# Multi-head attention with output projection, residual and pooled channel gate

A Trainium2 kernel in raw Bass, and a series of changes to it. Each change is traced through the code, then its result is given.

The kernel runs 16 batch items, each as 8 heads of 16 steps, where one step covers 128 keys against half of the 1024 queries. The sync queue moves data, the tensor engine forms projections, scores and value sums in PSUM, and the scalar engine takes exponentials of scores whose row maximum was subtracted through an extra matmul row. Operands are split into a high and a low float32r part; gpsimd and the vector engine share the low parts of the exponentials by step number. Small rings (`p_raw`, `p_hi`, `p_lo`, three score banks) carry the steps, and work for neighbouring heads and batches is interleaved at fixed places by `beside` and `seam`. Ordering between engines is by explicit semaphores, whose awaited counts after set-up are computed from batch, head and step indices.

## The inputs

The reference program's inputs, by name, type and shape:

~~~text
x: float32 [16, 512, 32, 32]
L0_conv_W_qkv: float32 [512, 1536]
L0_conv_b_qkv: float32 [1536]
L0_conv_W_out: float32 [512, 512]
L0_conv_b_out: float32 [512]
L1_conv_w_guide: float32 [128, 512]
L1_conv_w_fuse: float32 [512, 128]
L1_conv_bn_gamma: float32 [512]
L1_conv_bn_beta: float32 [512]
L1_conv_bn_mean: float32 [512]
L1_conv_bn_var: float32 [512]
~~~

## The kernel

This version passes the check below.

~~~python
from contextlib import ExitStack
import concourse.bass as bass
from concourse import mybir
P = 128
F32 = mybir.dt.float32
F32R = mybir.dt.float32r
ALU = mybir.AluOpType
ACT = mybir.ActivationFunctionType
AX_X = mybir.AxisListType.X
BATCH, C, TOK = 16, 512, 1024
HEADS, DK, RED = 8, 64, 128
CK = C // P
HALF = TOK // 2
KT = TOK // P
PAIRS = HEADS // 2
UNITS = 2 * KT
STEPS = HEADS * UNITS
QKV = 3 * DK
VW = DK + 1
LAG = 2
SCORE_BANKS, HI_BUFS, LO_BUFS, RAW_BUFS = 3, 3, 2, 2
SCALE = DK ** -0.5
BN_EPS = 1e-5
QK_AT = {0: 0, 3: 1}
MAX_AT = {6: 0, 7: 1, 8: 2, 9: 3, 11: 4, 12: 5, 13: 6, 14: 7}
SHIFT1_AT, SHIFT0_AT = 1, 11
OUT_AT = {4: (0, 0), 5: (0, 1), 6: (0, 2), 7: (0, 3), 12: (1, 0), 13: (1, 1), 14: (1, 2), 15: (1, 3)}
POOL_LO = (7, 9, 12, 14)
DEN_AT, RCP_AT, NORM_AT, RES_AT = (10, 2), (12, 4), (15, 7), (0, 8)
X_AT = {6: (5, 8, 11, 14), 7: (1, 4, 7, 10)}
SEAM = [("qk", 0), ("v", 0), ("qk", 1), ("v", 1), ("out", 0, 0), ("v", 2), ("out", 0, 1), ("max", 0),
        ("v", 3), ("out", 0, 2), ("out", 0, 3), ("max", 1), ("v", 4), ("out", 1, 0), ("max", 2),
        ("out", 1, 1), ("v", 5), ("out", 1, 2), ("max", 3), ("out", 1, 3), ("v", 6), ("max", 4),
        ("gate1",), ("v", 7), ("max", 5), ("gate2",), ("max", 6), ("shift",), ("max", 7)]
def seam(ends, begins):
    return [i for i in SEAM if (ends if i[0] in ("out", "gate1", "gate2") else begins)]
def beside(h, u):
    items = []
    if u in QK_AT and h + 1 < HEADS:
        items.append(("qk", h + 1, QK_AT[u]))
    if u == SHIFT1_AT:
        items.append(("shift", h, 1))
    if u in OUT_AT and h % 2 == 0 and h > 0:
        items.append(("out", h // 2 - 1, *OUT_AT[u]))
    if u in MAX_AT and h + 1 < HEADS:
        items.append(("max", h + 1, MAX_AT[u]))
    if u == SHIFT0_AT and h + 1 < HEADS:
        items.append(("shift", h + 1, 0))
    return items
def lo_done(g):
    pool = g % UNITS in POOL_LO
    return pool, sum((i % UNITS in POOL_LO) == pool for i in range(g + 1))
LO_POOL = HEADS * len(POOL_LO)
LO_DVE = STEPS - LO_POOL
def attention_block_kernel(nc, x, w_qkv, b_qkv, w_out, b_out, w_guide, w_fuse, gamma, beta, mean, var, out):
    x_v = x.rearrange("b (k p) h w -> b p k (h w)", p=P)
    out_v = out.rearrange("b (k p) h w -> b p k (h w)", p=P)
    wq_v = w_qkv.rearrange("(k p) n -> p k n", p=P)
    with ExitStack() as ctx:
        def sb(name, shape, dt=F32):
            return ctx.enter_context(nc.sbuf_tensor(name, shape, dt))
        def sem(name):
            return ctx.enter_context(nc.semaphore(name))
        wqkv_hi = sb("wqkv_hi", [P, CK, 3 * C], F32R)
        wqkv_lo = sb("wqkv_lo", [P, CK, 3 * C], F32R)
        wout_hi = sb("wout_hi", [P, PAIRS, C], F32R)
        wout_lo = sb("wout_lo", [P, PAIRS, C], F32R)
        x_hi = sb("x_hi", [P, CK, TOK], F32R)
        x_lo = sb("x_lo", [P, CK, TOK], F32R)
        x_raw = sb("x_raw", [P, HALF])
        v_hi = sb("v_hi", [P, KT, HEADS * VW], F32R)
        v_lo = sb("v_lo", [P, KT, HEADS * VW], F32R)
        q_both = sb("q_both", [P, 2, TOK], F32R)
        k_twice = sb("k_twice", [P, 2, TOK], F32R)
        k_low = sb("k_low", [P, 2, TOK], F32R)
        q_shift = sb("q_shift", [P, 2, HALF], F32R)
        p_raw = sb("p_raw", [P, RAW_BUFS, HALF])
        p_hi = sb("p_hi", [P, HI_BUFS, HALF], F32R)
        p_lo = sb("p_lo", [P, LO_BUFS, HALF], F32R)
        acc = sb("acc", [P, CK, TOK])
        res_hi = sb("res_hi", [P, TOK], F32R)
        res_lo = sb("res_lo", [P, TOK], F32R)
        den_rows = sb("den_rows", [32, HALF])
        res = sb("res", [P, 2, HALF])
        den_sp = sb("den_sp", [P, HALF // P])
        rcp_sp = sb("rcp_sp", [P, HALF // P])
        top = sb("top", [P, 2, KT])
        top_row = sb("top_row", [4, 2, P], F32R)
        ident = sb("ident", [P, P])
        guide_t = sb("guide_t", [P, CK, RED])
        fuse_t = sb("fuse_t", [P, C])
        b_qk = sb("b_qk", [P, HEADS])
        b_v = sb("b_v", [P, PAIRS])
        b_res = sb("b_res", [P, CK])
        bn = sb("bn", [P, 4, CK])
        bn_scale = sb("bn_scale", [P, CK])
        bn_shift = sb("bn_shift", [P, CK])
        tmp = sb("tmp", [P, 4, CK])
        sums = sb("sums", [P, CK, 2])
        avg = sb("avg", [P, CK])
        y1 = sb("y1", [P, 1])
        y2 = sb("y2", [P, 4, CK])
        rcp_dram = nc.dram_tensor("rcp_dram", [2, HALF], F32, kind="Internal").ap()
        ps_s = ctx.enter_context(nc.psum_tensor("ps_s", [P, SCORE_BANKS, HALF], F32))
        ps_o = ctx.enter_context(nc.psum_tensor("ps_o", [P, 2, HALF], F32))
        ps_m = ctx.enter_context(nc.psum_tensor("ps_m", [P, 2, HALF], F32))
        ps_p = ctx.enter_context(nc.psum_tensor("ps_p", [P, HALF], F32))
        w_loaded = sem("w_loaded")
        w_hi_done = sem("w_hi_done")
        w_lo_done = sem("w_lo_done")
        vec_loaded = sem("vec_loaded")
        consts_done = sem("consts_done")
        tr_ps = sem("tr_ps")
        tr_done = sem("tr_done")
        b_ps = sem("b_ps")
        b_done = sem("b_done")
        std_in = sem("std_in")
        std_done = sem("std_done")
        set_chain = sem("set_chain")
        x_loaded = sem("x_loaded")
        x_hi_done = sem("x_hi_done")
        x_lo_done = sem("x_lo_done")
        acc_loaded = sem("acc_loaded")
        qk_ps = sem("qk_ps")
        v_ps = sem("v_ps")
        max_ps = sem("max_ps")
        shift_ps = sem("shift_ps")
        score_ps = sem("score_ps")
        pv_ps = sem("pv_ps")
        out_ps = sem("out_ps")
        gate1_ps = sem("gate1_ps")
        gate2_ps = sem("gate2_ps")
        qk_hi_done = sem("qk_hi_done")
        v_hi_done = sem("v_hi_done")
        top_row_done = sem("top_row_done")
        p_hi_done = sem("p_hi_done")
        p_raw_done = sem("p_raw_done")
        den_done = sem("den_done")
        res_hi_done = sem("res_hi_done")
        y_done = sem("y_done")
        qk_lo_done = sem("qk_lo_done")
        v_lo_done = sem("v_lo_done")
        max_done = sem("max_done")
        p_lo_dve = sem("p_lo_dve")
        rcp_done = sem("rcp_done")
        norm_done = sem("norm_done")
        out_done = sem("out_done")
        avg_done = sem("avg_done")
        y1_done = sem("y1_done")
        y2_done = sem("y2_done")
        gate_chain = sem("gate_chain")
        p_lo_pool = sem("p_lo_pool")
        res_lo_done = sem("res_lo_done")
        shift_in = [sem("shift_in0"), sem("shift_in1")]
        den_spread = sem("den_spread")
        rcp_out = sem("rcp_out")
        rcp_in = sem("rcp_in")
        stored = sem("stored")
        half_cols = [slice(0, HALF), slice(HALF, TOK)]
        def rows(h):
            return slice(DK * (h % 2), DK * (h % 2) + DK)
        def last(n, m=1):
            return lambda b, i: b * (n * m) + (i + 1) * m
        n_qk = n_shift = n_head_half = last(2 * HEADS)
        n_pair_half = last(2 * PAIRS)
        n_v = last(KT)
        n_max = last(HEADS * KT)
        n_step = last(STEPS)
        n_out = last(PAIRS * 2 * CK)
        n_one = last(1)
        n_x = last(2 * CK)
        n_x_dma = last(2 * CK, 16)
        n_shift_dma = last(HEADS, 32)
        n_head_half_dma = last(2 * HEADS, 16)
        out_i = lambda p, half, m: (p * 2 + half) * CK + m
        block = ctx.enter_context(nc.Block())
        @block.sync
        def _(sp):
            flat = acc[:].rearrange("p k n -> p (k n)")
            def load_first_x(j):
                if j:
                    sp.wait_ge(x_lo_done, j)
                sp.dma_start(x_raw[:, :], x_v[0][:, j // 2, half_cols[j % 2]]).then_inc(x_loaded, 16)
            for part in range(2):
                if part:
                    sp.wait_ge(w_lo_done, 1)
                sp.dma_start(flat[:, 0:2 * 3 * C].rearrange("p (k n) -> p k n", k=2),
                             wq_v[:, 2 * part:2 * part + 2, :]).then_inc(w_loaded, 16)
                load_first_x(part)
                if part == 0:
                    sp.dma_start(bn[:, 0, :], gamma.rearrange("(k p) -> p k", p=P),
                                 allow_slow_non_contiguous=True).then_inc(vec_loaded, 16)
                    sp.dma_start(bn[:, 1, :], beta.rearrange("(k p) -> p k", p=P),
                                 allow_slow_non_contiguous=True).then_inc(vec_loaded, 16)
                    sp.dma_start(bn[:, 2, :], mean.rearrange("(k p) -> p k", p=P),
                                 allow_slow_non_contiguous=True).then_inc(vec_loaded, 16)
                    sp.dma_start(bn[:, 3, :], var.rearrange("(k p) -> p k", p=P),
                                 allow_slow_non_contiguous=True).then_inc(vec_loaded, 16)
                    sp.dma_start(tmp[:, 3, :], b_out.rearrange("(k p) -> p k", p=P),
                                 allow_slow_non_contiguous=True).then_inc(vec_loaded, 16)
                    sp.dma_start(b_qk[:, :], b_qkv.rearrange("(h j) -> j h", j=QKV)[0:P, :],
                                 allow_slow_non_contiguous=True).then_inc(vec_loaded, 16)
                    by_pair = b_qkv.rearrange("(q t j) -> t j q", t=2, j=QKV)
                    for t in range(2):
                        sp.dma_start(b_v[rows(t), :], by_pair[t, P:QKV, :],
                                 allow_slow_non_contiguous=True).then_inc(vec_loaded, 16)
            sp.wait_ge(w_lo_done, 2)
            sp.dma_start(flat[:, 0:PAIRS * C].rearrange("p (q n) -> p q n", q=PAIRS),
                         w_out.rearrange("(q p) n -> p q n", p=P)).then_inc(w_loaded, 16)
            sp.dma_start(flat[:, 2048:2560], w_guide).then_inc(w_loaded, 16)
            sp.dma_start(flat[:, 2560:3072].rearrange("p (k r) -> p k r", k=CK),
                         w_fuse.rearrange("(k p) r -> p k r", p=P)).then_inc(w_loaded, 16)
            def load_x(b, j):
                sp.wait_ge(x_lo_done, n_x(b, j - 1) if j else n_x(b - 1, 2 * CK - 1))
                sp.dma_start(x_raw[:, :], x_v[b][:, j // 2, half_cols[j % 2]]).then_inc(x_loaded, 16)
            def shift_operand(b, h, half):
                sp.wait_ge(top_row_done, n_shift(b, 2 * h + half))
                sp.dma_start(q_shift[0:DK, half, :].bitcast(F32),
                             q_both[0:DK, h % 2, half_cols[half]].bitcast(F32)).then_inc(shift_in[half], 16)
                sp.dma_start(q_shift[DK:DK + 1, half, :].bitcast(F32),
                             top_row[:, half, :].bitcast(F32)).then_inc(shift_in[half], 16)
            def spread_den(b, h, half):
                i = 2 * h + half
                sp.wait_ge(den_done, n_head_half(b, i))
                row = 0 if h % 2 == 0 else 31
                sp.dma_start(den_sp[:, :], den_rows[row:row + 1, :]).then_inc(den_spread, 16)
            def spread_rcp(b, h, half):
                i = 2 * h + half
                sp.wait_ge(rcp_done, n_head_half(b, i))
                sp.dma_start(rcp_dram[half].rearrange("(p a) -> p a", p=P), rcp_sp[:, :]).then_inc(rcp_out, 16)
                sp.wait_ge(rcp_out, n_head_half_dma(b, i))
                sp.dma_start(res[rows(h), half, :], rcp_dram[half].partition_broadcast(DK)).then_inc(rcp_in, 16)
            def attention(b, has_next):
                chunk = 0
                for h in range(HEADS):
                    for u in range(UNITS):
                        for item in beside(h, u):
                            if item[0] == "shift":
                                shift_operand(b, item[1], item[2])
                        if u == DEN_AT[0]:
                            spread_den(b, h, 0)
                        if u == DEN_AT[1] and h:
                            spread_den(b, h - 1, 1)
                        if u == RCP_AT[0]:
                            spread_rcp(b, h, 0)
                        if u == RCP_AT[1] and h:
                            spread_rcp(b, h - 1, 1)
                        if has_next and h in X_AT and u + 2 in X_AT[h]:
                            load_x(b + 1, chunk)
                            chunk += 1
                        if has_next and h == HEADS - 2 and u == UNITS - 1:
                            load_x(b + 1, chunk)
                            chunk += 1
            def end(b, has_next, items):
                spread_den(b, HEADS - 1, 1)
                spread_rcp(b, HEADS - 1, 1)
                for item in items:
                    if item[0] == "shift":
                        shift_operand(b + 1, 0, 0)
                for m in range(CK):
                    sp.wait_ge(y_done, b * CK + m + 1)
                    sp.dma_start(out_v[b][:, m, :], acc[:, m, :]).then_inc(stored, 16)
                sp.wait_ge(stored, b * (CK * 16) + CK * 16)
                if has_next:
                    sp.dma_start(acc[:, :, :], x_v[b + 1]).then_inc(acc_loaded, 16)
            for j in range(2, 2 * CK):
                load_first_x(j)
            sp.wait_ge(w_lo_done, 3)
            sp.wait_ge(tr_ps, 2)
            sp.wait_ge(b_ps, 1)
            sp.dma_start(acc[:, :, :], x_v[0]).then_inc(acc_loaded, 16)
            shift_operand(0, 0, 0)
            with sp.Fori(0, BATCH - 1) as b:
                attention(b, True)
                end(b, True, seam(True, True))
            attention(BATCH - 1, False)
            end(BATCH - 1, False, seam(True, False))
        @block.gpsimd
        def _(pool):
            nc.gpsimd.memset(ident[:, :], 0.0).then_inc(consts_done, 1)
            nc.gpsimd.memset(v_hi[:, :, :].bitcast(F32), 1.0).then_inc(consts_done, 1)
            nc.gpsimd.memset(v_lo[:, :, :].bitcast(F32), 0.0).then_inc(consts_done, 1)
            pool.wait_ge(consts_done, 3)
            nc.gpsimd.memset(k_low[DK:P, :, :].bitcast(F32), 1.0).then_inc(consts_done, 1)
            pool.wait_ge(consts_done, 4)
            nc.gpsimd.affine_select(out=ident[:, :], in_=ident[:, :], compare_op=ALU.not_equal, fill=1.0,
                                    base=0, pattern=[[-1, P]], channel_multiplier=1).then_inc(consts_done, 1)
            def split_x(b, j):
                pool.wait_ge(x_hi_done, n_x(b, j))
                cols = (slice(None), j // 2, half_cols[j % 2])
                nc.gpsimd.tensor_tensor(out=x_lo[cols], in0=x_raw[:, :], in1=x_hi[cols].bitcast(F32),
                                        op=ALU.subtract).then_inc(x_lo_done, 1)
            def split_res(b, p, half):
                pool.wait_ge(res_hi_done, n_pair_half(b, 2 * p + half))
                nc.gpsimd.tensor_tensor(out=res_lo[:, half_cols[half]], in0=res[:, half, :],
                                        in1=res_hi[:, half_cols[half]].bitcast(F32),
                                        op=ALU.subtract).then_inc(res_lo_done, 1)
            def attention(b, has_next):
                chunk = 0
                for g in range(STEPS):
                    h, u = divmod(g, UNITS)
                    if lo_done(g)[0]:
                        pool.wait_ge(p_raw_done, n_step(b, g))
                        pool.wait_ge(pv_ps, n_step(b, g - LO_BUFS))
                        nc.gpsimd.tensor_tensor(out=p_lo[:, g % LO_BUFS, :], in0=p_raw[:, g % RAW_BUFS, :],
                                                in1=p_hi[:, g % HI_BUFS, :].bitcast(F32),
                                                op=ALU.subtract).then_inc(p_lo_pool, 1)
                    if h and h % 2 == 0 and u in RES_AT:
                        split_res(b, h // 2 - 1, RES_AT.index(u))
                    if has_next and h in X_AT and u in X_AT[h]:
                        split_x(b + 1, chunk)
                        chunk += 1
            def end(b):
                split_res(b, PAIRS - 1, 0)
                split_res(b, PAIRS - 1, 1)
            for j in range(2 * CK):
                split_x(0, j)
            with pool.Fori(0, BATCH - 1) as b:
                attention(b, True)
                end(b)
            attention(BATCH - 1, False)
            end(BATCH - 1)
        @block.scalar
        def _(act):
            flat = acc[:].rearrange("p k n -> p (k n)")
            act.wait_ge(std_in, 1)
            nc.scalar.activation(tmp[:, 1, :], tmp[:, 0, :], ACT.Sqrt).then_inc(std_done, 1)
            def split_x(b, j):
                act.wait_ge(x_loaded, n_x_dma(b, j))
                nc.scalar.activation(x_hi[:, j // 2, half_cols[j % 2]], x_raw[:, :],
                                     ACT.Copy).then_inc(x_hi_done, 1)
            def qk(b, h, half):
                act.wait_ge(qk_ps, n_qk(b, 2 * h + half))
                cols = (h % 2, half_cols[half])
                nc.scalar.activation(q_both[(slice(0, DK), *cols)], ps_p[0:DK, :], ACT.Identity,
                                     bias=b_qk[0:DK, h:h + 1])
                nc.scalar.activation(k_twice[(slice(DK, P), *cols)], ps_p[DK:P, :], ACT.Identity,
                                     bias=b_qk[DK:P, h:h + 1])
                nc.scalar.activation(k_twice[(slice(0, DK), *cols)], ps_p[DK:P, :], ACT.Identity,
                                     bias=b_qk[DK:P, h:h + 1]).then_inc(qk_hi_done, 1)
            def v(b, kt):
                act.wait_ge(v_ps, n_v(b, kt))
                nc.scalar.activation(v_hi[:, kt, :].rearrange("p (h j) -> p h j", j=VW)[:, :, 0:DK],
                                     ps_s[:, kt % SCORE_BANKS, :].rearrange("p (h j) -> p h j", j=DK),
                                     ACT.Copy).then_inc(v_hi_done, 1)
            def shift(b, h, half):
                act.wait_ge(shift_ps, n_shift(b, 2 * h + half))
                if h:
                    act.wait_ge(shift_in[half], n_shift_dma(b, h - 1))
                nc.scalar.activation(top_row[:, half, :], ps_p[0:4, 0:P], ACT.Copy,
                                     scale=-1.0).then_inc(top_row_done, 1)
            def den(b, h, half):
                i = 2 * h + half
                act.wait_ge(pv_ps, n_step(b, h * UNITS + half * KT + KT - 1))
                if i:
                    act.wait_ge(den_spread, n_head_half_dma(b, i - 1))
                at = DK if h % 2 == 0 else DK - 32
                nc.scalar.activation(den_rows[:, :], ps_o[at:at + 32, half, :], ACT.Copy).then_inc(den_done, 1)
            def split_res(b, p, half):
                act.wait_ge(norm_done, n_head_half(b, 2 * (2 * p + 1) + half))
                if p:
                    act.wait_ge(out_ps, n_out(b, out_i(p - 1, half, CK - 1)))
                nc.scalar.activation(res_hi[:, half_cols[half]], res[:, half, :],
                                     ACT.Copy).then_inc(res_hi_done, 1)
            def attention(b, has_next):
                chunk = 0
                for g in range(STEPS):
                    h, u = divmod(g, UNITS)
                    act.wait_ge(score_ps, n_step(b, g))
                    if g >= HI_BUFS:
                        act.wait_ge(pv_ps, n_step(b, g - HI_BUFS))
                    nc.scalar.activation(p_hi[:, g % HI_BUFS, :], ps_s[:, g % SCORE_BANKS, :], ACT.Exp,
                                         scale=SCALE).then_inc(p_hi_done, 1)
                    if g >= RAW_BUFS:
                        by_pool, n = lo_done(g - RAW_BUFS)
                        if by_pool:
                            act.wait_ge(p_lo_pool, b * LO_POOL + n)
                        else:
                            act.wait_ge(p_lo_dve, b * LO_DVE + n)
                    nc.scalar.activation(p_raw[:, g % RAW_BUFS, :], ps_s[:, g % SCORE_BANKS, :], ACT.Exp,
                                         scale=SCALE).then_inc(p_raw_done, 1)
                    for item in beside(h, u):
                        if item[0] == "qk":
                            qk(b, item[1], item[2])
                        if item[0] == "shift":
                            shift(b, item[1], item[2])
                    if u == DEN_AT[0]:
                        den(b, h, 0)
                    if u == DEN_AT[1] and h:
                        den(b, h - 1, 1)
                    if u in RES_AT and h and h % 2 == 0:
                        split_res(b, h // 2 - 1, RES_AT.index(u))
                    if has_next and h in X_AT and u in X_AT[h]:
                        if chunk == 0:
                            act.wait_ge(qk_ps, n_qk(b, 2 * HEADS - 1))
                        split_x(b + 1, chunk)
                        chunk += 1
            def between(b, nb, items):
                for item in items:
                    if item[0] == "qk":
                        qk(nb, 0, item[1])
                    if item[0] == "v":
                        v(nb, item[1])
                    if item[0] == "shift":
                        shift(nb, 0, 0)
                    if item == ("out", 0, 0):
                        split_res(b, PAIRS - 1, 0)
                    if item == ("out", 1, 0):
                        split_res(b, PAIRS - 1, 1)
            def gate(b):
                act.wait_ge(y2_done, n_one(b, 0))
                for m in range(CK):
                    nc.scalar.activation(acc[:, m, :], acc[:, m, :], ACT.Identity,
                                         bias=y2[:, 3, m:m + 1]).then_inc(y_done, 1)
            for part in range(2):
                act.wait_ge(w_loaded, 16 * (part + 1))
                nc.scalar.activation(wqkv_hi[:, 2 * part:2 * part + 2, :].rearrange("p k n -> p (k n)"),
                                     flat[:, 0:2 * 3 * C], ACT.Copy).then_inc(w_hi_done, 1)
                split_x(0, part)
            act.wait_ge(w_loaded, 16 * 5)
            nc.scalar.activation(wout_hi[:, :, :].rearrange("p q n -> p (q n)"), flat[:, 0:PAIRS * C],
                                 ACT.Copy).then_inc(w_hi_done, 1)
            for j in range(2, 2 * CK):
                split_x(0, j)
            act.wait_ge(vec_loaded, 16 * 8)
            act.wait_ge(consts_done, 4)
            between(0, 0, seam(False, True))
            with act.Fori(0, BATCH - 1) as b:
                attention(b, True)
                den(b, HEADS - 1, 1)
                between(b, b + 1, seam(True, True))
                gate(b)
            attention(BATCH - 1, False)
            den(BATCH - 1, HEADS - 1, 1)
            between(BATCH - 1, BATCH, seam(True, False))
            gate(BATCH - 1)
        @block.vector
        def _(dve):
            flat = acc[:].rearrange("p k n -> p (k n)")
            chained = [0]
            def link(ins):
                chained[0] += 1
                ins.then_inc(set_chain, 1)
                dve.wait_ge(set_chain, chained[0])
            dve.wait_ge(vec_loaded, 16 * 8)
            nc.vector.tensor_scalar(tmp[:, 0, :], bn[:, 3, :], BN_EPS, None, ALU.add).then_inc(std_in, 1)
            dve.wait_ge(std_done, 1)
            link(nc.vector.reciprocal(tmp[:, 2, :], tmp[:, 1, :]))
            link(nc.vector.tensor_tensor(out=tmp[:, 1, :], in0=tmp[:, 2, :], in1=tmp[:, 2, :], op=ALU.mult))
            link(nc.vector.tensor_tensor(out=tmp[:, 1, :], in0=tmp[:, 1, :], in1=tmp[:, 0, :], op=ALU.mult))
            link(nc.vector.tensor_scalar(tmp[:, 1, :], tmp[:, 1, :], -0.5, 1.5, ALU.mult, ALU.add))
            link(nc.vector.tensor_tensor(out=tmp[:, 2, :], in0=tmp[:, 2, :], in1=tmp[:, 1, :], op=ALU.mult))
            link(nc.vector.tensor_tensor(out=bn_scale[:, :], in0=tmp[:, 2, :], in1=bn[:, 0, :], op=ALU.mult))
            link(nc.vector.tensor_tensor(out=tmp[:, 1, :], in0=bn_scale[:, :], in1=bn[:, 2, :], op=ALU.mult))
            link(nc.vector.tensor_tensor(out=bn_shift[:, :], in0=bn[:, 1, :], in1=tmp[:, 1, :], op=ALU.subtract))
            for part in range(2):
                dve.wait_ge(w_hi_done, part + 1)
                nc.vector.tensor_tensor(out=wqkv_lo[:, 2 * part:2 * part + 2, :].rearrange("p k n -> p (k n)"),
                                        in0=flat[:, 0:2 * 3 * C],
                                        in1=wqkv_hi[:, 2 * part:2 * part + 2, :].rearrange("p k n -> p (k n)").bitcast(F32),
                                        op=ALU.subtract).then_inc(w_lo_done, 1)
            dve.wait_ge(w_hi_done, 3)
            nc.vector.tensor_tensor(out=wout_lo[:, :, :].rearrange("p q n -> p (q n)"), in0=flat[:, 0:PAIRS * C],
                                    in1=wout_hi[:, :, :].rearrange("p q n -> p (q n)").bitcast(F32),
                                    op=ALU.subtract).then_inc(w_lo_done, 1)
            dve.wait_ge(tr_ps, 2)
            nc.vector.tensor_copy(guide_t[:, :, :].rearrange("p k r -> p (k r)"), ps_m[:, 0, :]).then_inc(tr_done, 1)
            nc.vector.tensor_copy(fuse_t[:, :], ps_m[:, 1, :]).then_inc(tr_done, 1)
            dve.wait_ge(b_ps, 1)
            nc.vector.tensor_tensor(out=b_res[:, :], in0=ps_p[:, 0:CK], in1=tmp[:, 3, :],
                                    op=ALU.add).then_inc(b_done, 1)
            def qk(b, h, half):
                dve.wait_ge(qk_hi_done, n_qk(b, 2 * h + half))
                cols = (h % 2, half_cols[half])
                nc.vector.scalar_tensor_tensor(out=q_both[(slice(DK, P), *cols)], in0=ps_p[0:DK, :],
                                               scalar=b_qk[0:DK, h:h + 1],
                                               in1=q_both[(slice(0, DK), *cols)].bitcast(F32),
                                               op0=ALU.add, op1=ALU.subtract)
                nc.vector.scalar_tensor_tensor(out=k_low[(slice(0, DK), *cols)], in0=ps_p[DK:P, :],
                                               scalar=b_qk[DK:P, h:h + 1],
                                               in1=k_twice[(slice(DK, P), *cols)].bitcast(F32),
                                               op0=ALU.add, op1=ALU.subtract).then_inc(qk_lo_done, 1)
            def v(b, kt):
                dve.wait_ge(v_hi_done, n_v(b, kt))
                cols = [t[:, kt, :].rearrange("p (h j) -> p h j", j=VW)[:, :, 0:DK] for t in (v_lo, v_hi)]
                nc.vector.tensor_tensor(out=cols[0],
                                        in0=ps_s[:, kt % SCORE_BANKS, :].rearrange("p (h j) -> p h j", j=DK),
                                        in1=cols[1].bitcast(F32), op=ALU.subtract).then_inc(v_lo_done, 1)
            def row_max(b, h, qt):
                dve.wait_ge(max_ps, n_max(b, h * KT + qt))
                nc.vector.tensor_reduce(out=top[:, h % 2, qt:qt + 1], in_=ps_m[:, :, :].rearrange("p a n -> p (a n)"),
                                        op=ALU.max, axis=AX_X).then_inc(max_done, 1)
            def out_add(b, p, half, m):
                i = out_i(p, half, m)
                dve.wait_ge(out_ps, n_out(b, i))
                if p == 0:
                    dve.wait_ge(acc_loaded, b * 16 + 16)
                else:
                    dve.wait_ge(out_done, n_out(b, i - 2 * CK))
                to = acc[:, m, half_cols[half]]
                if p < PAIRS - 1:
                    nc.vector.tensor_tensor(out=to, in0=ps_p[:, :], in1=to, op=ALU.add).then_inc(out_done, 1)
                else:
                    nc.vector.scalar_tensor_tensor(out=to, in0=ps_p[:, :], scalar=1.0, in1=to, op0=ALU.mult,
                                                   op1=ALU.add, accum_out=sums[:, m, half:half + 1]).then_inc(out_done, 1)
            def reciprocal(b, h, half):
                dve.wait_ge(den_spread, n_head_half_dma(b, 2 * h + half))
                nc.vector.reciprocal(rcp_sp[:, :], den_sp[:, :]).then_inc(rcp_done, 1)
            def normalise(b, h, half):
                dve.wait_ge(rcp_in, n_head_half_dma(b, 2 * h + half))
                nc.vector.tensor_tensor(out=res[rows(h), half, :], in0=ps_o[rows(h), half, :],
                                        in1=res[rows(h), half, :], op=ALU.mult).then_inc(norm_done, 1)
            def attention(b):
                for g in range(STEPS):
                    h, u = divmod(g, UNITS)
                    by_pool, n = lo_done(g)
                    if not by_pool:
                        dve.wait_ge(p_raw_done, n_step(b, g))
                        if g >= LO_BUFS:
                            dve.wait_ge(pv_ps, n_step(b, g - LO_BUFS))
                        nc.vector.tensor_tensor(out=p_lo[:, g % LO_BUFS, :], in0=p_raw[:, g % RAW_BUFS, :],
                                                in1=p_hi[:, g % HI_BUFS, :].bitcast(F32),
                                                op=ALU.subtract).then_inc(p_lo_dve, 1)
                    for item in beside(h, u):
                        if item[0] == "qk":
                            qk(b, item[1], item[2])
                        if item[0] == "max":
                            row_max(b, item[1], item[2])
                        if item[0] == "out":
                            out_add(b, *item[1:])
                    if u == RCP_AT[0]:
                        reciprocal(b, h, 0)
                    if u == RCP_AT[1] and h:
                        reciprocal(b, h - 1, 1)
                    if u == NORM_AT[0]:
                        normalise(b, h, 0)
                    if u == NORM_AT[1] and h:
                        normalise(b, h - 1, 1)
            gate_links = 5
            def between(b, nb, items):
                links = [0]
                def chain(ins):
                    links[0] += 1
                    ins.then_inc(gate_chain, 1)
                    dve.wait_ge(gate_chain, b * gate_links + links[0])
                for item in items:
                    if item[0] == "qk":
                        qk(nb, 0, item[1])
                    if item[0] == "v":
                        v(nb, item[1])
                    if item[0] == "max":
                        row_max(nb, 0, item[1])
                    if item == ("out", 0, 1):
                        reciprocal(b, HEADS - 1, 1)
                    if item == ("out", 1, 0):
                        normalise(b, HEADS - 1, 1)
                    if item[0] == "out":
                        out_add(b, PAIRS - 1, item[1], item[2])
                    if item == ("out", 1, CK - 1):
                        dve.wait_ge(out_done, n_out(b, out_i(PAIRS - 1, 1, CK - 1)))
                        chain(nc.vector.tensor_tensor(out=y2[:, 0, :], in0=sums[:, :, 0], in1=sums[:, :, 1], op=ALU.add))
                        nc.vector.scalar_tensor_tensor(out=avg[:, :], in0=y2[:, 0, :], scalar=1.0 / TOK, in1=b_res[:, :],
                                                       op0=ALU.mult, op1=ALU.add).then_inc(avg_done, 1)
                    if item[0] == "gate1":
                        dve.wait_ge(gate1_ps, n_one(b, 0))
                        nc.vector.tensor_scalar(y1[:, :], ps_p[:, 0:1], 0.0, 6.0, ALU.max, ALU.min).then_inc(y1_done, 1)
                    if item[0] == "gate2":
                        dve.wait_ge(gate2_ps, n_one(b, 0))
                        chain(nc.vector.tensor_tensor(out=y2[:, 1, :], in0=ps_p[:, 0:CK], in1=bn_scale[:, :], op=ALU.mult))
                        chain(nc.vector.tensor_tensor(out=y2[:, 2, :], in0=y2[:, 1, :], in1=bn_shift[:, :], op=ALU.add))
                        chain(nc.vector.tensor_scalar(y2[:, 1, :], y2[:, 2, :], 0.0, 6.0, ALU.max, ALU.min))
                        chain(nc.vector.tensor_tensor(out=y2[:, 2, :], in0=y2[:, 1, :], in1=b_res[:, :], op=ALU.add))
                        nc.vector.tensor_copy(y2[:, 3, :], y2[:, 2, :]).then_inc(y2_done, 1)
            dve.wait_ge(consts_done, 4)
            between(0, 0, seam(False, True))
            with dve.Fori(0, BATCH - 1) as b:
                attention(b)
                between(b, b + 1, seam(True, True))
            attention(BATCH - 1)
            between(BATCH - 1, BATCH, seam(True, False))
        @block.tensor
        def _(pe):
            flat = acc[:].rearrange("p k n -> p (k n)")
            mm = nc.tensor.matmul
            pe.wait_ge(consts_done, 5)
            pe.wait_ge(w_loaded, 16 * 5)
            pe.wait_ge(vec_loaded, 16 * 8)
            for k in range(CK):
                done = nc.tensor.transpose(ps_m[:, 0, k * P:(k + 1) * P], flat[:, 2048 + k * P:2048 + (k + 1) * P], ident[:, :])
            done.then_inc(tr_ps, 1)
            for k in range(CK):
                done = nc.tensor.transpose(ps_m[:, 1, k * P:(k + 1) * P], flat[:, 2560 + k * P:2560 + (k + 1) * P], ident[:, :])
            done.then_inc(tr_ps, 1)
            for m in range(CK):
                for q in range(PAIRS):
                    done = mm(ps_p[:, m:m + 1], flat[:, q * C + m * P:q * C + (m + 1) * P], b_v[:, q:q + 1],
                              start=(q == 0), stop=(q == PAIRS - 1))
            done.then_inc(b_ps, 1)
            def split3(to, pairs):
                n = 3 * len(pairs)
                i = 0
                for a_hi, a_lo, b_hi, b_lo in pairs:
                    for a, c in ((a_hi, b_hi), (a_hi, b_lo), (a_lo, b_hi)):
                        done = mm(to, a, c, start=(i == 0), stop=(i == n - 1))
                        i += 1
                return done
            def qk(b, h, half, free):
                free()
                if h == 0:
                    pe.wait_ge(x_lo_done, n_x(b, 2 * CK - 1))
                w, t = slice(h * QKV, h * QKV + P), half_cols[half]
                split3(ps_p[:, :], [(wqkv_hi[:, k, w], wqkv_lo[:, k, w], x_hi[:, k, t], x_lo[:, k, t])
                                    for k in range(CK)]).then_inc(qk_ps, 1)
            def v(b, kt):
                if kt >= SCORE_BANKS:
                    pe.wait_ge(v_lo_done, n_v(b, kt - SCORE_BANKS))
                t = slice(kt * P, (kt + 1) * P)
                w_v = [w[:, :, :].rearrange("p k (h j) -> p k h j", j=QKV)[:, :, :, P:QKV] for w in (wqkv_hi, wqkv_lo)]
                split3(ps_s[:, kt % SCORE_BANKS, :], [(x_hi[:, k, t], x_lo[:, k, t], w_v[0][:, k], w_v[1][:, k])
                                                      for k in range(CK)]).then_inc(v_ps, 1)
            def row_max(b, h, qt):
                if qt == 0:
                    pe.wait_ge(qk_lo_done, n_qk(b, 2 * h + 1))
                if qt or h:
                    pe.wait_ge(max_done, n_max(b, h * KT + qt - 1))
                for kh in range(2):
                    done = mm(ps_m[:, kh, :], q_both[:, h % 2, qt * P:(qt + 1) * P],
                              k_twice[:, h % 2, half_cols[kh]], start=True, stop=True)
                done.then_inc(max_ps, 1)
            def shift(b, h, half, free):
                free()
                pe.wait_ge(max_done, n_max(b, h * KT + 4 * half + 3))
                nc.tensor.transpose(ps_p[0:4, 0:P], top[:, h % 2, 4 * half:4 * half + 4],
                                    ident[:, :]).then_inc(shift_ps, 1)
            def out_proj(b, p, half, m, free):
                free()
                pe.wait_ge(res_lo_done, n_pair_half(b, 2 * p + half))
                w, t = slice(m * P, (m + 1) * P), half_cols[half]
                split3(ps_p[:, :], [(wout_hi[:, p, w], wout_lo[:, p, w], res_hi[:, t], res_lo[:, t])]).then_inc(out_ps, 1)
            def scores(b, g):
                h, u = divmod(g, UNITS)
                half, kt = divmod(u, KT)
                if g >= SCORE_BANKS:
                    pe.wait_ge(p_raw_done, n_step(b, g - SCORE_BANKS))
                else:
                    pe.wait_ge(v_lo_done, n_v(b, KT - 1))
                if kt == 0:
                    pe.wait_ge(shift_in[half], n_shift_dma(b, h))
                keys = slice(kt * P, (kt + 1) * P)
                to = ps_s[:, g % SCORE_BANKS, :]
                mm(to, k_twice[:, h % 2, keys], q_both[:, h % 2, half_cols[half]], start=True, stop=False)
                mm(to, k_low[0:DK + 1, h % 2, keys], q_shift[0:DK + 1, half, :],
                   start=False, stop=True).then_inc(score_ps, 1)
            def values(b, g):
                h, u = divmod(g, UNITS)
                half, kt = divmod(u, KT)
                if kt == 0 and h:
                    pe.wait_ge(norm_done, n_head_half(b, 2 * (h - 1) + half))
                at = h * VW if h % 2 == 0 else h * VW - DK
                cols = slice(at, at + P)
                to = ps_o[:, half, :]
                pe.wait_ge(p_hi_done, n_step(b, g))
                mm(to, v_hi[:, kt, cols], p_hi[:, g % HI_BUFS, :], start=(kt == 0), stop=False)
                mm(to, v_lo[:, kt, cols], p_hi[:, g % HI_BUFS, :], start=False, stop=False)
                by_pool, n = lo_done(g)
                if by_pool:
                    pe.wait_ge(p_lo_pool, b * LO_POOL + n)
                else:
                    pe.wait_ge(p_lo_dve, b * LO_DVE + n)
                mm(to, v_hi[:, kt, cols], p_lo[:, g % LO_BUFS, :], start=False, stop=(kt == KT - 1)).then_inc(pv_ps, 1)
            reader = [None]
            def free():
                if reader[0]:
                    pe.wait_ge(*reader[0])
            def shared(item, b):
                kind = item[0]
                if kind == "qk":
                    qk(b, item[1], item[2], free)
                    reader[0] = (qk_lo_done, n_qk(b, 2 * item[1] + item[2]))
                if kind == "shift":
                    shift(b, item[1], item[2], free)
                    reader[0] = (top_row_done, n_shift(b, 2 * item[1] + item[2]))
                if kind == "out":
                    out_proj(b, *item[1:], free)
                    reader[0] = (out_done, n_out(b, out_i(*item[1:])))
            def attention(b):
                reader[0] = (top_row_done, n_shift(b, 0))
                for g in range(STEPS + LAG):
                    if g < STEPS:
                        scores(b, g)
                    if g >= LAG:
                        values(b, g - LAG)
                    if g < STEPS:
                        for item in beside(*divmod(g, UNITS)):
                            if item[0] == "max":
                                row_max(b, item[1], item[2])
                            else:
                                shared(item, b)
            def between(b, nb, items):
                for item in items:
                    if item[0] == "qk":
                        shared(("qk", 0, item[1]), nb)
                    if item[0] == "v":
                        v(nb, item[1])
                    if item[0] == "max":
                        row_max(nb, 0, item[1])
                    if item[0] == "shift":
                        shared(("shift", 0, 0), nb)
                    if item[0] == "out":
                        shared(("out", PAIRS - 1, item[1], item[2]), b)
                    if item[0] == "gate1":
                        free()
                        pe.wait_ge(avg_done, n_one(b, 0))
                        for k in range(CK):
                            done = mm(ps_p[:, 0:1], guide_t[:, k, :], avg[:, k:k + 1], start=(k == 0), stop=(k == CK - 1))
                        done.then_inc(gate1_ps, 1)
                        reader[0] = (y1_done, n_one(b, 0))
                    if item[0] == "gate2":
                        free()
                        for m in range(CK):
                            done = mm(ps_p[:, m:m + 1], fuse_t[:, m * P:(m + 1) * P], y1[:, :], start=True, stop=True)
                        done.then_inc(gate2_ps, 1)
                        reader[0] = (y2_done, n_one(b, 0))
            pe.wait_ge(w_lo_done, 3)
            pe.wait_ge(tr_done, 2)
            reader[0] = (b_done, 1)
            between(0, 0, seam(False, True))
            with pe.Fori(0, BATCH - 1) as b:
                attention(b)
                between(b, b + 1, seam(True, True))
            attention(BATCH - 1)
            between(BATCH - 1, BATCH, seam(True, False))
_INS = ["x", "L0_conv_W_qkv", "L0_conv_b_qkv", "L0_conv_W_out", "L0_conv_b_out", "L1_conv_w_guide", "L1_conv_w_fuse",
        "L1_conv_bn_gamma", "L1_conv_bn_beta", "L1_conv_bn_mean", "L1_conv_bn_var"]
_OUTS = [((16, 512, 32, 32), "float32")]
def kernel(**inputs):
    import numpy as _np
    import concourse.bacc as _bacc
    from concourse import mybir as _mybir
    from concourse.bass_utils import run_bass_kernel_spmd as _run
    nc = _bacc.Bacc("TRN2", target_bir_lowering=False, num_devices=1, dynamic_dma_scratch_size=4096)
    arrays, args = {}, []
    for name in _INS:
        a = _np.ascontiguousarray(inputs[name])
        arrays[f"in_{name}_dram"] = a
        args.append(nc.dram_tensor(f"in_{name}_dram", a.shape, _mybir.dt.from_np(a.dtype), kind="ExternalInput").ap())
    for i, (shape, dtype) in enumerate(_OUTS):
        dt = _mybir.dt.from_np(_np.dtype(dtype))
        args.append(nc.dram_tensor(f"out_{i}_dram", shape, dt, kind="ExternalOutput").ap())
    attention_block_kernel(nc, *args)
    r = _run(nc, [arrays], core_ids=[0])
    return r.results[0]["out_0_dram"]
~~~

## The check

Each version is built for the chip and then run in the instruction-level simulator with its race detector on. The run must end, and the outputs must be finite and agree with the reference within bounds. A version can fail by a data race (a PSUM bank conflict among them), a semaphore race, a deadlock, NaN or inf, wrong values, a read of memory that it has not written, or a refusal by the build. The simulator fills memory that was never written with NaN and refuses most reads of bytes that still belong to an earlier tile.

## Change 1, to the kernel above

~~~diff
--- before.py
+++ after.py
@@ -17,8 +17,8 @@
 STEPS = HEADS * UNITS
 QKV = 3 * DK
 VW = DK + 1
-LAG = 2
-SCORE_BANKS, HI_BUFS, LO_BUFS, RAW_BUFS = 3, 3, 2, 2
+LAG = 3
+SCORE_BANKS, HI_BUFS, LO_BUFS, RAW_BUFS = 3, 4, 3, 3
 SCALE = DK ** -0.5
 BN_EPS = 1e-5
 QK_AT = {0: 0, 3: 1}
~~~

The change raises LAG to 3 and gives p_hi four slots and p_lo and p_raw three each. Two things are to be checked: whether every p_raw, p_hi and p_lo slot is rewritten only after its last reader has finished, and whether each pv_ps count awaited by den and the exponentials comes from a values call that the tensor engine reaches without depending on that same wait.

`p_raw` slot `g % 3` is read only by that step's subtract on gpsimd or vector, and the scalar engine awaits that subtract for step g - 3 through `lo_done(g - RAW_BUFS)`. `p_hi` slot `g % 4` is read by the subtract and by two matmuls of `values`; its rewrite awaits `pv_ps` for g - 4. The third matmul raises `pv_ps` after waiting for the subtract, and the Trainium skill's page "PSUM — Partial Sum Buffer" says MATMULs complete in program order, so the count covers every reader. `p_lo` slot `g % 3` is rewritten after `pv_ps` for g - 3. Steps opening a batch follow `den(b, HEADS - 1, 1)`, which awaits step 127. Every slot holds.

Iteration g of the tensor engine calls `scores(b, g)`, then `values(b, g - LAG)`. The `p_hi` wait needs step g - 4, called in iteration g - 1. `den` at u = 10 needs step u = 7, called in iteration u = 10; at u = 2 it needs the previous head's u = 15, called in iteration u = 2. Those calls use exponentials issued three steps earlier. The `norm_done` counts that `values` awaits at kt = 0 belong to the vector engine's u = 15 of the previous head and u = 7, ahead of the calls in iterations u = 3 and u = 11. Step 127 is called in iteration 130, the last of 131. No wait feeds itself.

Verdict: it passes the check.

Result: the version passed the check.

## Change 2, to the kernel above

~~~diff
--- before.py
+++ after.py
@@ -177,16 +177,11 @@
         @block.sync
         def _(sp):
             flat = acc[:].rearrange("p k n -> p (k n)")
-            def load_first_x(j):
-                if j:
-                    sp.wait_ge(x_lo_done, j)
-                sp.dma_start(x_raw[:, :], x_v[0][:, j // 2, half_cols[j % 2]]).then_inc(x_loaded, 16)
             for part in range(2):
                 if part:
                     sp.wait_ge(w_lo_done, 1)
                 sp.dma_start(flat[:, 0:2 * 3 * C].rearrange("p (k n) -> p k n", k=2),
                              wq_v[:, 2 * part:2 * part + 2, :]).then_inc(w_loaded, 16)
-                load_first_x(part)
                 if part == 0:
                     sp.dma_start(bn[:, 0, :], gamma.rearrange("(k p) -> p k", p=P),
                                  allow_slow_non_contiguous=True).then_inc(vec_loaded, 16)
@@ -263,8 +258,10 @@
                 sp.wait_ge(stored, b * (CK * 16) + CK * 16)
                 if has_next:
                     sp.dma_start(acc[:, :, :], x_v[b + 1]).then_inc(acc_loaded, 16)
-            for j in range(2, 2 * CK):
-                load_first_x(j)
+            for j in range(2 * CK):
+                if j:
+                    sp.wait_ge(x_lo_done, j)
+                sp.dma_start(x_raw[:, :], x_v[0][:, j // 2, half_cols[j % 2]]).then_inc(x_loaded, 16)
             sp.wait_ge(w_lo_done, 3)
             sp.wait_ge(tr_ps, 2)
             sp.wait_ge(b_ps, 1)
@@ -416,11 +413,12 @@
                 act.wait_ge(w_loaded, 16 * (part + 1))
                 nc.scalar.activation(wqkv_hi[:, 2 * part:2 * part + 2, :].rearrange("p k n -> p (k n)"),
                                      flat[:, 0:2 * 3 * C], ACT.Copy).then_inc(w_hi_done, 1)
-                split_x(0, part)
+                for j in range(2 * part, 2 * part + 2):
+                    split_x(0, j)
             act.wait_ge(w_loaded, 16 * 5)
             nc.scalar.activation(wout_hi[:, :, :].rearrange("p q n -> p (q n)"), flat[:, 0:PAIRS * C],
                                  ACT.Copy).then_inc(w_hi_done, 1)
-            for j in range(2, 2 * CK):
+            for j in range(4, 2 * CK):
                 split_x(0, j)
             act.wait_ge(vec_loaded, 16 * 8)
             act.wait_ge(consts_done, 4)
~~~

The change moves all first-batch x loads behind the weight loads on the sync queue and has the scalar engine split two x chunks after each half of w_qkv. Two things are to be checked: whether each x_loaded count awaited by split_x can arrive before the scalar engine's next w_hi_done increment, and whether x_raw is reloaded only after both splits of the previous chunk have read it.

The scalar engine writes the first half of `wqkv_hi`, raises `w_hi_done` to 1 and enters `split_x(0, 0)`, which awaits `x_loaded` 16. On the sync queue every first-batch DMA that raises `x_loaded` is now in `for j in range(2 * CK):`, behind `sp.wait_ge(w_lo_done, 2)`. Vector turns `w_hi_done` 1 into `w_lo_done` 1, which releases the second weight load, and then awaits `w_hi_done` 2. The scalar engine raises that only in part 1, after `split_x(0, 0)` and `split_x(0, 1)`. So the first `x_loaded` count cannot arrive before the next `w_hi_done` increment.

The reload itself is ordered: load j awaits `x_lo_done` j, raised by the gpsimd subtract that reads `x_raw`, and that subtract awaits `x_hi_done`, raised by the scalar read. This place holds.

The circle closes in four steps. Scalar waits for `x_loaded` 16, held at 0 by the sync queue; sync waits for `w_lo_done` 2 with 1 present; vector waits for `w_hi_done` 2 with 1 present; that increment stands behind the scalar engine's own wait. Gpsimd awaits `x_hi_done` 1 and the tensor engine awaits `w_loaded` 80, of which 32 arrive. The kernel deadlocks during weight loading.

Verdict: it deadlocks.

Result: the version deadlocked.

~~~text
DeadlockException: Deadlock detected!
simulate(): machine quiescent with 28 timeline(s) still parked — deadlock:
  core 0 I-1001: parked on DeviceAcquire { device: Engine { engine: Activation, component: WAIT_STAGE }, role: OTHER, parts: DeviceParts { mask: 65535, mode: 0 } }
  core 0 I-1003: parked on DeviceAcquire { device: Engine { engine: Activation, component: WAIT_STAGE }, role: OTHER, parts: DeviceParts { mask: 65535, mode: 0 } }
  core 0 I-1005: parked on DeviceAcquire { device: Engine { engine: Activation, component: WAIT_STAGE }, role: OTHER, parts: DeviceParts { mask: 65535, mode: 0 } }
  core 0 I-1007: parked on DeviceAcquire { device: Engine { engine: Activation, component: WAIT_STAGE }, role: OTHER, parts: DeviceParts { mask: 65535, mode: 0 } }
[cut]
~~~

## Change 3, to the kernel above

~~~diff
--- before.py
+++ after.py
@@ -290,10 +290,11 @@
                 cols = (slice(None), j // 2, half_cols[j % 2])
                 nc.gpsimd.tensor_tensor(out=x_lo[cols], in0=x_raw[:, :], in1=x_hi[cols].bitcast(F32),
                                         op=ALU.subtract).then_inc(x_lo_done, 1)
-            def split_res(b, p, half):
-                pool.wait_ge(res_hi_done, n_pair_half(b, 2 * p + half))
-                nc.gpsimd.tensor_tensor(out=res_lo[:, half_cols[half]], in0=res[:, half, :],
-                                        in1=res_hi[:, half_cols[half]].bitcast(F32),
+            def split_res(b, h, half):
+                i = 2 * h + half
+                pool.wait_ge(res_hi_done, n_head_half(b, i))
+                nc.gpsimd.tensor_tensor(out=res_lo[rows(h), half_cols[half]], in0=res[rows(h), half, :],
+                                        in1=res_hi[rows(h), half_cols[half]].bitcast(F32),
                                         op=ALU.subtract).then_inc(res_lo_done, 1)
             def attention(b, has_next):
                 chunk = 0
@@ -305,14 +306,14 @@
                         nc.gpsimd.tensor_tensor(out=p_lo[:, g % LO_BUFS, :], in0=p_raw[:, g % RAW_BUFS, :],
                                                 in1=p_hi[:, g % HI_BUFS, :].bitcast(F32),
                                                 op=ALU.subtract).then_inc(p_lo_pool, 1)
-                    if h and h % 2 == 0 and u in RES_AT:
-                        split_res(b, h // 2 - 1, RES_AT.index(u))
+                    if h and u in RES_AT:
+                        split_res(b, h - 1, RES_AT.index(u))
                     if has_next and h in X_AT and u in X_AT[h]:
                         split_x(b + 1, chunk)
                         chunk += 1
             def end(b):
-                split_res(b, PAIRS - 1, 0)
-                split_res(b, PAIRS - 1, 1)
+                split_res(b, HEADS - 1, 0)
+                split_res(b, HEADS - 1, 1)
             for j in range(2 * CK):
                 split_x(0, j)
             with pool.Fori(0, BATCH - 1) as b:
~~~

The change makes the gpsimd split_res work on one head's rows of res at a time, called for each head and half with per-head counts. Two things are to be checked: whether the scalar engine's split_res raises res_hi_done to every n_head_half count that gpsimd awaits, and whether the res_lo_done count awaited in out_proj implies that both heads' rows of res_lo are written.

The scalar engine's `split_res` is unchanged: it runs per pair, under `if u in RES_AT and h and h % 2 == 0`, and its first increment of `res_hi_done` comes at h = 2, u = 0, step 32. It makes 8 increments a batch, while gpsimd now awaits `n_head_half` counts up to 16. Gpsimd's first call is at h = 1, u = 0, step 16, awaiting 1 while the count is 0.

By then gpsimd has made its `p_lo` for u = 7, 9, 12 and 14 of head 0, so `p_lo_pool` is 4. The fifth belongs to step 23, behind the stalled wait. The scalar engine at step 25 reuses the `p_raw` slot of step 23 and awaits `p_lo_pool` 5. Step 25 lies seven steps before step 32, so gpsimd waits for scalar and scalar for gpsimd. The tensor engine stops in `values` for step 23 on the same count. This is a deadlock.

At the second place, `out_proj` for pair 0, half 0 awaits `res_lo_done` 1, which head 0 alone would satisfy; head 1's rows come with the third increment. That fault lies at head 2, u = 4, after the stall.

Verdict: it deadlocks.

Result: the version deadlocked.

~~~text
DeadlockException: Deadlock detected!
simulate(): machine quiescent with 10 timeline(s) still parked — deadlock:
  Core 0: ACT waits for PL, PL waits for ACT.
  The program has branches, so an instruction said to be still to come may never run.
  Core 0: ACT is stuck at I-1366 (Activation, kernel.py:381): p_lo_pool (Sem144) is 4 and must be >= 5. PL I-612 (TensorTensor, kernel.py:306) adds 1 on each pass of its loop, and PL is stuck in that loop at I-635; 63 more instructions would add to it.
  Core 0: PL is stuck at I-635 (TensorTensor, kernel.py:296): res_hi_done (Sem131) is 0 and must be >= 1. ACT I-1445 (Activation, kernel.py:364) would add 1, but comes 44 instructions after I-1366, where ACT is stuck; 15 more instructions would add to it.
[cut]
~~~
